# A change to a kernel

A Trainium2 kernel in raw Bass. Each change is traced through the code before it is run; then its result is given, and at the end why.

## The inputs

From the reference program:

~~~python
kernel_name = 'mk_conv_attn_hybrid_d2_conv_nhwc384_r4_f24f1f'
~~~

The reference program's inputs, by name, type and shape:

~~~text
x: float32 [32, 16, 16, 96]
L0_conv_w_qkv: float32 [96, 288]
L0_conv_b_qkv: float32 [288]
L0_conv_w_proj: float32 [96, 96]
L0_conv_b_proj: float32 [96]
L1_attn_qkv_w: float32 [96, 288]
L1_attn_qkv_b: float32 [288]
L1_attn_proj_w: float32 [96, 96]
L1_attn_proj_b: float32 [96]
L1_attn_lambda_k1: float32 [12, 8]
L1_attn_lambda_v1: float32 [12, 8]
L1_attn_lambda_k2: float32 [12, 8]
L1_attn_lambda_v2: float32 [12, 8]
L1_ffn_gate_w: float32 [96, 4]
L1_ffn_gate_b: float32 [4]
L1_ffn_w1: float32 [4, 96, 384]
L1_ffn_b1: float32 [4, 384]
L1_ffn_w2: float32 [4, 384, 96]
L1_ffn_b2: float32 [4, 96]
~~~

## The kernel

This version passes the check below. Parts that the changes do not touch are left out, as marked.

~~~python
from contextlib import ExitStack
import math
import numpy as np
# ... lines 4 to 9 stand in the diff
ACT = mybir.ActivationFunctionType
AX = mybir.AxisListType
B, HI, WI, C = 32, 16, 16, 96
WS = 8
NH, HD = 12, 8
T = WS * WS
TP = 2 * T
IM = 2
NB = B // IM
NI = HI * WI // TP
NP = IM * NI
N = IM * HI * WI
NIT = HI * WI
NW = N // T
NWI = NIT // T
HP = NH // 2
PARTS = 3
SLOTS = 6
KROWS = 2 * SLOTS * HD
MROWS = 2 * NH
# ... lines 30 to 33 left out
NE, HID = 4, 4 * C
CH = HID // 128
FT = 512
NFT = NB * N // FT
FP = FT // TP
NPA = NB * NP
VW = 32
def build(nc, x, w0, b0, wp0, bp0, w1a, b1a, wp1, bp1, lk1, lv1, lk2, lv2, gw, gb, ew1, eb1, ew2, eb2, out):
    with ExitStack() as ctx:
        def sb(name, shape, dt=F32):
            return ctx.enter_context(nc.sbuf_tensor(name, shape, dt))
        def sem(name):
            return ctx.enter_context(nc.semaphore(name))
        ident = sb("ident", [128, 128])
        group_mean = sb("group_mean", [C, C])
        head_of = sb("head_of", [C, NH])
        head_rows = sb("head_rows", [NH, C])
# ... lines 51 to 56 left out
        lower = sb("lower", [128, NE, NE])
        minus_half = sb("minus_half", [128, NP])
        ln_eps = sb("ln_eps", [128, NP])
        wqkv0 = sb("wqkv0", [C + 1, 3 * C])
# ... lines 61 to 66 stand in the diff
        wproj1 = sb("wproj1", [C, C])
        bproj1 = sb("bproj1", [C + 1, C])
        gate_w = sb("gate_w", [C + 1, NE])
        up_w = sb("up_w", [C + 1, NE, HID])
        down_w = sb("down_w", [128, NE, CH, C])
        down_b = sb("down_b", [C, NE])
        lam_in = sb("lam_in", [NH, 4, HD])
        lam_prod = sb("lam_prod", [NH, 2, HD])
        lam_sum = sb("lam_sum", [NH, 2])
        lam_exp = sb("lam_exp", [NH, 2])
        lam_dif = sb("lam_dif", [NH, 1])
        lam_keep = sb("lam_keep", [NH, 1])
        lam_col = sb("lam_col", [C, 1])
        t2_all = sb("t2_all", [128, NPA, C])
        h2T_all = sb("h2T_all", [C + 1, NB * N])
        scores = sb("scores", [128, NPA, NE])
# ... lines 83 to 99 left out
        q_packed = [sb1(f"q_packed{u}", [KROWS + MROWS, HP, N], BF16) for u in range(2)]
        k_packed = sb1("k_packed", [KROWS, HP, N], BF16)
        k_split = [sb1(f"k_split{u}", [KROWS + MROWS, HP, NW, 2, T], BF16) for u in range(2)]
        v_heads = [sb1(f"v_heads{u}", [128, NW, HP, VW]) for u in range(2)]
        neg_max = sb1("neg_max", [128, NH])
        neg_max_parts = sb1("neg_max_parts", [128, MROWS], BF16)
        probs = [sb1(f"probs{p}", [128, HP, TP]) for p in range(2)]
        o_sb = sb1("o_sb", [C, IM, 2 * NIT])
        o_rden = sb1("o_rden", [128, NI * NH])
        o_norm = sb1("o_norm", [128, NP * NH, HD])
# ... lines 110 to 131 left out
        g_shift = sb("g_shift", [128, NPA, NE])
        g_exp = sb("g_exp", [128, NPA, NE])
        g_sum = sb("g_sum", [128, NPA])
        g_rsum = sb("g_rsum", [128, NPA])
        g_prob = sb("g_prob", [128, NPA, NE])
        g_above = sb("g_above", [128, NPA, NE, NE])
        g_equal = sb("g_equal", [128, NPA, NE, NE])
        g_rank = sb("g_rank", [128, NPA * NE])
# ... lines 140 to 146 stand in the diff
        mix_dram = nc.dram_tensor("mix_dram", [NPA, NE, 128], F32, kind="Internal").ap()
        parts_dram = nc.dram_tensor("parts_dram", [2, 2, PARTS, C, N], BF16, kind="Internal").ap()
        ps = ctx.enter_context(nc.psum_tensor("ps", [128, 8, 512], F32))
# ... lines 150 to 155 left out
        v_ps = ps[:, FRONT, 0:NW * HP * HD].rearrange("p (w a d) -> p w a d", w=NW, d=HD)
        s_ps = ps[:, S_BANKS:S_BANKS + 2, 0:HP * T].rearrange("p b (h s) -> p b h s", s=T)
        pT_ps = ps[:, P_BANKS:P_BANKS + 2, 0:3 * TP]
        max_ps = ps[KROWS:KROWS + MROWS, P_BANKS, 3 * TP:3 * TP + TP // 2].bitcast(BF16)
        o_ps = ps[0:C, OUT_B, :]
        oT1_ps = ps[:, TAIL_A, 0:NI * NH * 16].rearrange("p (h d) -> p h d", d=16)
# ... lines 162 to 170 left out
        gate_ps = ps[:, TAIL_B, 0:NP * NE].rearrange("p (q e) -> p q e", q=NP)
        up_ps = [ps[:, n, :] for n in range(4)]
        down_ps = [ps[0:C, 4 + n, :] for n in range(2)]
# ... lines 174 to 176 left out
        experts_loaded = sem("experts_loaded")
# ... lines 178 to 181 left out
        mix_loaded = [sem(f"mix_loaded{u}") for u in range(2)]
# ... lines 183 to 185 left out
        consts_ready = sem("consts_ready")
# ... lines 187 to 193 left out
        lam_col_ready = sem("lam_col_ready")
        lam_col_copied = sem("lam_col_copied")
# ... lines 196 to 201 stand in the diff
        gn_stats_ready = sem("gn_stats_ready")
        gmean_ready = sem("gmean_ready")
# ... lines 204 to 268 left out
        h2T_kept = sem("h2T_kept")
        gate_ready = sem("gate_ready")
        gate_copied = sem("gate_copied")
        g_step = sem("g_step")
        g_shift_ready = sem("g_shift_ready")
        g_exp_ready = sem("g_exp_ready")
# ... lines 275 to 282 stand in the diff
        out_ready = sem("out_ready")
        blk = ctx.enter_context(nc.Block())
# ... lines 285 to 288 left out
        def is_first(t):
            return isinstance(t, int) and t == 0
        def after(k, u, n):
            return k + (u + n) // 2, (u + n) % 2
        def schedule(eng, iteration):
            def one(b):
                iteration(b // 2, b % 2, b + 2 < NB, b + 1 < NB, b < NB, 1 <= b <= NB, b >= 2)
            for b in range(2):
                one(b)
            with eng.Fori(1, NB // 2 - 1) as k:
                for u in range(2):
                    iteration(k, u, True, True, True, True, True)
            for b in range(NB - 2, NB + 2):
                one(b)
        @blk.sync
        def _(sp):
            def load(dst, src, s):
                sp.dma_start(dst, src).then_inc(s, 16)
            def load_block(dst, k, u, s):
                for im in range(IM):
                    for wr in range(NI):
                        for wc in range(2):
                            src = x[bass.ds(IM * (2 * k + u) + im, 1), wr * WS:(wr + 1) * WS, wc * WS:(wc + 1) * WS, :]
                            load(dst[wc * T:(wc + 1) * T, im * NI + wr, :], src.rearrange("b i j c -> (b i) j c"), s)
            def pack(k, u):
                n = nth(k, u)
                for s, part3 in enumerate((q_part3, k_part3)):
                    if s == 1:
                        if not is_first(k):
                            sp.wait_ge(shifted_ready, NP * (n - 2))
                        if not (is_first(k) and u == 0):
                            sp.wait_ge(k_split_ready, n - 1)
                    sp.wait_ge(part3, n)
                    sp.dma_start(parts_dram[u, s, :, :, :].rearrange("a c n -> c a n"), parts[s][:, :, :])\
                        .then_inc(parts_stored, 16)
                sp.wait_ge(parts_stored, 32 * n)
                half = SLOTS * HD
                for s, dst in enumerate((q_packed[u], k_packed)):
                    for part, slot, count in ((0, 0, 3), (1, 3, 2), (2, 5, 1)):
                        for odd in range(2):
                            src = parts_dram[u, s, :, odd * C // 2:(odd + 1) * C // 2, :]\
                                .rearrange("a (d h) n -> a d (h n)", d=HD)
                            src = src[part:part + 1].broadcast_to([count, HD, HP * N]) if s == 0 else src[0:count]
                            at = odd * half + slot * HD
                            load(dst[at:at + count * HD, :, :].rearrange("p h n -> p (h n)"), src, packed_loaded)
            load_block(x_in[0], 0, 0, x_loaded[0])
            load(wqkv0[0:C, :], w0, weights_loaded)
            load(wqkv0[C:C + 1, :], b0.rearrange("(a n) -> a n", a=1), weights_loaded)
            load_block(x_in[1], 0, 1, x_loaded[1])
            load(wproj0[0:C, :], wp0, weights_loaded)
            load(wproj0[C:C + 1, :], bp0.rearrange("(a n) -> a n", a=1), weights_loaded)
            load(wqkv1[0:C, :], w1a, weights_loaded)
            load(wqkv1[C:C + 1, :], b1a.rearrange("(a n) -> a n", a=1), weights_loaded)
            load(wproj1[:, :], wp1, weights_loaded)
            for n, a in enumerate((lk1, lv1, lk2, lv2)):
# ... lines 344 to 349 stand in the diff
            load(up_w[0:C, :, :], ew1.rearrange("e c n -> c e n"), experts_loaded)
            load(up_w[C:C + 1, :, :], eb1.rearrange("(a e) n -> a e n", a=1), experts_loaded)
            load(down_w[:, :, :, :].rearrange("p e c n -> p (e c) n"),
                 ew2.rearrange("e (c p) n -> p (e c) n", p=128), experts_loaded)
            sp.dma_start(down_b[:, :], eb2.rearrange("e n -> n e"), allow_slow_non_contiguous=True)\
                .then_inc(experts_loaded, 16)
            def fetch(k, u):
                met(sp)
                sp.wait_ge(x_kept, nth(k, u) - 2)
                sp.wait_ge(xT_ready, nth(k, u) - 2)
# ... lines 360 to 363 left out
            with sp.Fori(1, NB // 2 - 1) as k:
# ... lines 365 to 367 left out
            pack(NB // 2 - 1, 0)
            pack(NB // 2 - 1, 1)
            sp.wait_ge(mixT_copied, 1)
            mix_v = mix_dram.rearrange("(b t) e n -> (t e) b n", b=2)
            sp.dma_start(mix_v, mixT[:, :, :]).then_inc(mix_stored, 16)
            sp.wait_ge(mix_stored, 16)
            def load_mix(t, u):
                src = mix_dram[bass.ds(t * FP, FP), :, :].rearrange("(a t) e n -> a (t e n)", a=1)
                load(mix_rows[u][:, :, :, :].rearrange("p t e n -> p (t e n)"), src.broadcast_to([C, FP * NE * 128]),
                     mix_loaded[u])
            def store(k, u):
                sp.wait_ge(out_ready, nth(k, u))
                for im in range(2):
                    for wc in range(2):
                        for wr in range(2):
                            dst = out[bass.ds(2 * (2 * k + u) + im, 1), wr * WS:(wr + 1) * WS,
                                      wc * WS:(wc + 1) * WS, :]
                            sp.dma_start(dst.rearrange("b i j c -> (b i) j c"),
                                         out_sb[u][wc * T:(wc + 1) * T, im * NI + wr, :]).then_inc(out_stored[u], 16)
            load_mix(0, 0)
            load_mix(1, 1)
            for u in range(2):
                sp.wait_ge(scaled_step, 7 * (u + 1))
                load_mix(2 + u, u)
                store(0, u)
            with sp.Fori(1, NFT // 2 - 1) as k:
                for u in range(2):
                    sp.wait_ge(scaled_step, 7 * nth(k, u))
                    load_mix(2 * k + u + 2, u)
                    store(k, u)
            for u in range(2):
                store(NFT // 2 - 1, u)
            for u in range(2):
                sp.wait_ge(out_stored[u], 16 * 8 * (NFT // 2))
        @blk.gpsimd
        def _(pool):
# ... lines 404 to 409 left out
            pool.iota(offsets[:, :], pattern=[[-1, C]], base=0, channel_multiplier=1).then_inc(pool_const, 1)
# ... lines 411 to 414 left out
            def keep(t, view, pattern, base, mult, n):
                pool.affine_select(out=view, in_=view, compare_op=ALU.is_ge, fill=0.0, base=base,
                                   pattern=pattern, channel_multiplier=mult).then_inc(pool_const, 1)
            pool.affine_select(out=ident[:, :], in_=ident[:, :], compare_op=ALU.not_equal, fill=1.0, base=0,
                               pattern=[[-1, 128]], channel_multiplier=1).then_inc(pool_const, 1)
# ... lines 420 to 422 left out
            keep(head_of, head_of[:, :], [[-HD, NH]], 0, 1, 0)
            keep(head_rows, head_rows[:, :], [[1, C]], 0, -HD, 0)
            keep(block, blocks, [[-HD, NH], [0, HD]], 0, 1, 0)
            keep(lower, lower[:, :, :], [[1, NE], [-1, NE]], -1, 0, 0)
            keep(pair_rows, pair_rows[:, 0:1], [[0, 1]], KROWS // 2 - 1, -1, 0)
            keep(pair_rows, pair_rows[:, 1:2], [[0, 1]], -KROWS // 2, 1, 0)
            pool.wait_ge(pool_const, 18)
            keep(group_mean, groups, [[GC, C // GC], [0, GC]], GC - 1, -1, 0)
            keep(head_of, head_of[:, :], [[HD, NH]], HD - 1, -1, 0)
            keep(head_rows, head_rows[:, :], [[-1, C]], HD - 1, HD, 0)
            keep(block, blocks, [[HD, NH], [0, HD]], HD - 1, -1, 0)
            pool.wait_ge(pool_const, 22)
            pool.memset(xh[0][C:C + 1, :], 1.0).then_inc(consts_ready, 1)
            pool.memset(xh[1][C:C + 1, :], 1.0).then_inc(consts_ready, 1)
            pool.memset(oT_sb[C:C + 1, :], 1.0).then_inc(consts_ready, 1)
# ... lines 438 to 456 stand in the diff
                    .then_inc(gn_rstd_ready, 1)
            def third_part(k, u, s):
                pool.wait_ge((q_part2, k_part2)[s], nth(k, u))
                pool.tensor_tensor(parts[s][:, 2, :], rest[s][:, :], parts[s][:, 1, :], ALU.subtract)\
                    .then_inc((q_part3, k_part3)[s], 1)
            def ln_rstd(k, u, mv, var, rstd, mv_ready, var_ready, rstd_ready):
                pool.wait_ge(mv_ready, nth(k, u))
                pool.tensor_tensor(var[:, :], mv[:, :, 1], ln_eps[:, :], ALU.add).then_inc(var_ready, 1)
                pool.wait_ge(var_ready, nth(k, u))
                pool.tensor_tensor(rstd[:, :], var[:, :], minus_half[:, :], ALU.pow).then_inc(rstd_ready, 1)
            def iteration(k, u, norm, project, attend, tail_a, tail_b):
# ... lines 468 to 476 left out
                if tail_b:
                    kb, ub = after(k, u, -2)
                    pool.wait_ge(h2T_copied, nth(kb, ub))
                    pool.tensor_copy(h2T_all[0:C, bass.ds((2 * kb + ub) * N, N)], h2T[0:C, :]).then_inc(h2T_kept, 1)
            gn_rstd_of(0, 0)
# ... lines 482 to 488 stand in the diff
                pe.wait_ge(x_loaded[u], 16 * 2 * NP * (k + 1))
                pe.wait_ge(v_copied, 2 * (nth(k, u) - 1))
                for p in range(NP):
                    last = pe.transpose(xT_ps[:, p * TP:(p + 1) * TP], x_in[u][:, p, :], ident[:, :])
# ... lines 493 to 505 left out
            def v_proj(k, u, half):
# ... lines 507 to 510 left out
                for w in range(half * NWI, (half + 1) * NWI):
                    for odd in range(2):
                        last = pe.matmul(v_ps[odd * T:(odd + 1) * T, w, :, :], xh[u][:, w * T:(w + 1) * T],
                                         wv[:, :, odd, :], start=True, stop=True)
                last.then_inc(v_ready, 1)
            def scores_of(k, u, p):
# ... lines 517 to 521 left out
                for w2 in range(2):
                    w = 2 * p + w2
                    for hp in range(HP):
                        last = pe.matmul(s_ps[w2 * T:(w2 + 1) * T, hp // 3, 2 * (hp % 3):2 * (hp % 3) + 2, :],
                                         q_packed[u][0:KROWS, hp, w * T:(w + 1) * T],
                                         k_split[u][0:KROWS, hp, w, :, :], start=True, stop=True)
# ... lines 528 to 533 left out
            def shifted_scores(k, u, p):
                pe.wait_ge(max_packed, NP * (2 * k + u) + p + 1)
                for hp in range(HP):
# ... lines 537 to 587 left out
            def kv(k, u, im):
                pe.wait_ge(h1T_copied, nth(k, u))
                if im:
                    pe.wait_ge(gate_copied, nth(k, u) - 1)
# ... lines 592 to 622 left out
            def gate(k, u):
                pe.wait_ge(h2T_copied, nth(k, u))
                for p in range(NP):
                    last = pe.matmul(gate_ps[:, p, :], h2T[:, p * TP:(p + 1) * TP], gate_w[:, :],
                                     start=True, stop=True)
                last.then_inc(gate_ready, 1)
            def iteration(k, u, norm, project, attend, tail_a, tail_b):
                n, j, a, b = after(k, u, 2), after(k, u, 1), after(k, u, -1), after(k, u, -2)
                def when(there, step, *args):
                    if there:
                        step(*args)
# ... lines 634 to 668 left out
                when(tail_a, kv, *a, 1)
            pe.wait_ge(pool_const, 22)
            x_transpose(0, 0)
# ... lines 672 to 678 stand in the diff
            k_proj(0, 0)
            pe.wait_ge(lam_keep_ready, 1)
            pe.matmul(ps[0:C, TAIL_B, 0:1], head_rows[:, :], lam_keep[:, :], start=True, stop=True)\
                .then_inc(lam_col_ready, 1)
            v_proj(0, 0, 0)
            v_proj(0, 0, 1)
            x_transpose(0, 1)
            gmean(0, 1)
# ... lines 687 to 707 stand in the diff
                    pe.wait_ge(out_ready, t)
                for p in range(FP):
                    last = pe.transpose(final_ps[:, p, :], y_acc[u][:, p * TP:(p + 1) * TP], ident[0:C, 0:C])
                last.then_inc(final_ready, 1)
            def mix_transpose():
                pe.wait_ge(g_mix_ready, 1)
                for b in range(2):
                    last = pe.transpose(mixT_ps[:, b, :], g_mix[:, b * 128:(b + 1) * 128], ident[:, :])
# ... lines 716 to 738 stand in the diff
            def copy_xT(k, u):
                act.wait_ge(xT_ready, nth(k, u))
                act.wait_ge(xh_ready, nth(k, u) - 1)
                act.activation(xT[:, :], xT_ps, ACT.Copy).then_inc(xT_copied, 1)
            def first_part(k, u, s):
                act.wait_ge((q_ready, k_ready)[s], nth(k, u))
                act.wait_ge(parts_stored, 32 * (nth(k, u) - 1))
                act.activation(parts[s][:, 0, :], qk_ps, ACT.Copy).then_inc((q_part1, k_part1)[s], 1)
            def second_part(k, u, s):
                act.wait_ge((q_rest, k_rest)[s], nth(k, u))
                act.activation(parts[s][:, 1, :], rest[s][:, :], ACT.Copy).then_inc((q_part2, k_part2)[s], 1)
            def copy_v(k, u, half):
                act.wait_ge(v_ready, 2 * (2 * k + u) + half + 1)
                if not is_first(k):
                    act.wait_ge(pv_done, NP * (nth(k, u) - 2))
                ws = slice(half * NWI, (half + 1) * NWI)
                for odd in range(2):
                    last = act.activation(v_heads[u][odd * T:(odd + 1) * T, ws, :, odd * 16:odd * 16 + HD],
                                          v_ps[odd * T:(odd + 1) * T, ws, :, :], ACT.Copy)
                last.then_inc(v_copied, 1)
            def pack_max(k, u, p):
                act.wait_ge(max_ready, NP * (2 * k + u) + p + 1)
                act.activation(q_packed[u][KROWS:KROWS + MROWS, :, p * TP:(p + 1) * TP],
                               max_ps.unsqueeze(1).broadcast_to([MROWS, HP, TP]), ACT.Copy).then_inc(max_packed, 1)
            def exp_probs(k, u, p):
                done = NP * (2 * k + u) + p
                act.wait_ge(shifted_ready, done + 1)
                if not (is_first(k) and u == 0 and p < 2):
# ... lines 767 to 769 left out
            def copy_o(k, u, im):
                done = IM * (2 * k + u) + im
                act.wait_ge(pv_done, NI * (done + 1))
                if not (is_first(k) and u == 0):
                    act.wait_ge(oT1_ready, done - 1)
                act.activation(o_sb[:, im, :], o_ps, ACT.Copy).then_inc(o_copied, 1)
            def copy_oT(k, u):
                act.wait_ge(oT2_ready, nth(k, u))
                act.wait_ge(y0_ready, nth(k, u) - 1)
                act.activation(oT_sb[0:C, :], oT2_ps, ACT.Copy).then_inc(oT_copied, 1)
            def copy_h1T(k, u):
                act.wait_ge(h1T_ready, nth(k, u))
                if not is_first(k):
                    act.wait_ge(y1_ready, nth(k, u) - 2)
                act.activation(h1T[u][0:C, :], h1T_ps, ACT.Copy).then_inc(h1T_copied, 1)
            def keep_x(k, u):
# ... lines 786 to 788 left out
                act.activation(x_res[u][:, :, :], x_in[u][:, :, :], ACT.Copy).then_inc(x_kept, 1)
# ... lines 790 to 796 left out
            def copy_aproj(k, u):
                act.wait_ge(aproj_ready, nth(k, u))
                act.wait_ge(fold_ready, nth(k, u) - 1)
                act.activation(attn_proj[:, :, :], aproj_ps, ACT.Copy).then_inc(aproj_copied, 1)
            def copy_h2T(k, u):
                act.wait_ge(h2T_ready, nth(k, u))
                act.wait_ge(gate_ready, nth(k, u) - 1)
                act.wait_ge(h2T_kept, nth(k, u) - 1)
                act.activation(h2T[0:C, :], h2T_ps, ACT.Copy).then_inc(h2T_copied, 1)
            def iteration(k, u, norm, project, attend, tail_a, tail_b):
                n, j, a, b = after(k, u, 2), after(k, u, 1), after(k, u, -1), after(k, u, -2)
                def when(there, step, *args):
                    if there:
                        step(*args)
# ... lines 811 to 843 left out
            act.activation(wq1T[:, :], ps[0:C, TAIL_A, 0:C + 1], ACT.Copy, scale=SCALE).then_inc(wq1T_copied, 1)
# ... lines 845 to 847 left out
            keep_x(0, 0)
            copy_xT(0, 1)
# ... lines 850 to 864 stand in the diff
                dve.wait_ge(xT_copied, nth(k, u))
                for im in range(IM):
# ... lines 867 to 873 left out
            def gn_spread_of(k, u):
# ... lines 875 to 877 left out
                dve.tensor_tensor(gn_dif[:, :], gn_mv[:, :, 0], gn_mean[:, :], ALU.subtract).then_inc(gn_dif_ready, 1)
                dve.wait_ge(gn_dif_ready, nth(k, u))
                dve.tensor_tensor(gn_sq[:, :], gn_dif[:, :], gn_dif[:, :], ALU.mult).then_inc(gn_sq_ready, 1)
                dve.wait_ge(gn_sq_ready, nth(k, u))
                dve.tensor_tensor(gn_spread[:, :], gn_sq[:, :], gn_mv[:, :, 1], ALU.add).then_inc(spread_ready, 1)
            def gn_var_of(k, u):
                dve.wait_ge(gvar_ready, nth(k, u))
                dve.tensor_scalar(gn_var[:, :], gvar_ps, GN_EPS, None, ALU.add).then_inc(gn_var_ready, 1)
            def gn_apply(k, u):
                dve.wait_ge(gn_rstd_ready, nth(k, u))
                if not is_first(k):
                    dve.wait_ge(v_ready, 2 * (nth(k, u) - 2))
                for im in range(IM):
                    cols = slice(im * NIT, (im + 1) * NIT)
                    last = dve.tensor_scalar(xh[u][0:C, cols], xT[:, cols], gn_mean[:, im:im + 1],
                                             gn_rstd[:, im:im + 1], ALU.subtract, ALU.mult)
                last.then_inc(xh_ready, 1)
            def rest_of(k, u, s):
                dve.wait_ge((q_part1, k_part1)[s], nth(k, u))
                dve.wait_ge((q_part3, k_part3)[s], nth(k, u) - 1)
                dve.tensor_tensor(rest[s][:, :], qk_ps, parts[s][:, 0, :], ALU.subtract)\
                    .then_inc((q_rest, k_rest)[s], 1)
            def split_keys(k, u):
                dve.wait_ge(packed_loaded, 16 * 12 * nth(k, u))
                if not is_first(k):
                    dve.wait_ge(shifted_ready, NP * (nth(k, u) - 2))
                src = k_packed[:, :, :].rearrange("p h (w s) -> p (h w) s", s=T)
                dst = k_split[u][0:KROWS, :, :, :, :].rearrange("p h w b s -> p (h w) b s")
                for odd in range(2):
                    last = dve.tensor_scalar(dst[:, :, odd, :], src, pair_rows[:, odd:odd + 1], None, ALU.mult)
                last.then_inc(k_split_ready, 1)
            def maxima(k, u, p):
# ... lines 910 to 915 left out
                dve.tensor_copy(neg_max_parts[:, 0:NH], neg_max[:, :]).then_inc(max_part1, 1)
# ... lines 917 to 928 left out
            def residual1(k, u):
                dve.wait_ge(y0_ready, nth(k, u))
                dve.wait_ge(x_kept, nth(k, u))
                dve.tensor_tensor(t1[u][:, :, :], y0_ps, x_res[u][:, :, :], ALU.add).then_inc(t1_ready, 1)
# ... lines 933 to 961 left out
            def mask_attn(k, u):
                dve.wait_ge(attn_ready, nth(k, u))
                dve.wait_ge(aproj_ready, nth(k, u) - 1)
                dve.tensor_tensor(attn_sb[:, :, :], attn_ps, attn_mask[:, :].unsqueeze(1).broadcast_to([C, IM, C]),
                                  ALU.mult).then_inc(attn_masked, 1)
            def copy_fold(k, u):
                dve.wait_ge(fold_ready, nth(k, u))
                dve.wait_ge(y1_ready, nth(k, u) - 1)
                dve.tensor_tensor(fold_w[:, :, :], fold_ps, bproj1[:, :].unsqueeze(1).broadcast_to([C + 1, IM, C]),
                                  ALU.add).then_inc(fold_copied, 1)
            def residual2(k, u):
                pair = (2 * k + u) * NP
                dve.wait_ge(y1_ready, nth(k, u))
                dve.tensor_tensor(t2_all[:, bass.ds(pair, NP), :], y1_ps, t1[u][:, :, :], ALU.add).then_inc(t2_ready, 1)
# ... lines 976 to 985 left out
            def norm2(k, u):
# ... lines 987 to 989 left out
                for p in range(NP):
                    last = dve.tensor_scalar(h2[:, p, :],
                                             t2_all[:, bass.ds(pair + p, 1), :].rearrange("p a c -> p (a c)"),
                                             ln2_mv[:, p, 0:1], ln2_rstd[:, p:p + 1], ALU.subtract, ALU.mult)
                last.then_inc(h2_ready, 1)
            def copy_gate(k, u):
                dve.wait_ge(gate_ready, nth(k, u))
                dve.tensor_copy(scores[:, bass.ds((2 * k + u) * NP, NP), :], gate_ps).then_inc(gate_copied, 1)
            def iteration(k, u, norm, project, attend, tail_a, tail_b):
                n, j, a, b = after(k, u, 2), after(k, u, 1), after(k, u, -1), after(k, u, -2)
                def when(there, step, *args):
                    if there:
                        step(*args)
# ... lines 1003 to 1030 left out
            for u in range(2):
                for odd in range(2):
                    last = dve.memset(v_heads[u][odd * T:(odd + 1) * T, :, :, odd * 16 + HD:odd * 16 + HD + 1], 1.0)
                last.then_inc(zeros_set, 1)
            dve.wait_ge(pool_const, 22)
# ... lines 1036 to 1042 stand in the diff
            for s in range(2):
                last = dve.tensor_copy(wqk0[:, s, :].rearrange("p (b d a) -> p b d a", b=2, d=HD),
                                       wqkv0[:, s * C:(s + 1) * C].rearrange("p (a b d) -> p b d a", b=2, d=HD))
# ... lines 1046 to 1050 left out
            dve.tensor_tensor(offsets_sq[:, :], offsets_f[:, :], offsets_f[:, :], ALU.mult).then_inc(offs_sq_ready, 1)
            dve.wait_ge(weights_loaded, 16 * 14)
            dve.tensor_tensor(lam_prod[:, :, :], lam_in[:, 0:4:2, :], lam_in[:, 1:4:2, :], ALU.mult)\
                .then_inc(setup_step, 1)
            dve.wait_ge(setup_step, 4)
            dve.tensor_reduce(lam_sum[:, :], lam_prod[:, :, :], AX.X, ALU.add).then_inc(lam_sums, 1)
            dve.wait_ge(lam_exps, 1)
            dve.tensor_tensor(lam_dif[:, :], lam_exp[:, 1:2], lam_exp[:, 0:1], ALU.subtract).then_inc(setup_step, 1)
            dve.wait_ge(setup_step, 5)
            dve.tensor_scalar(lam_keep[:, :], lam_dif[:, :], 1.0 - LAMBDA_INIT, None, ALU.add)\
# ... lines 1061 to 1065 left out
            dve.scalar_tensor_tensor(attn_mask[:, :], gauss[:, :], lam_col[:, 0:1], block[:, :], ALU.mult, ALU.mult)\
                .then_inc(setup_step, 1)
            dve.wait_ge(setup_step, 6)
            gn_stats_of(0, 1)
# ... lines 1070 to 1076 stand in the diff
            def link(ins):
                steps[0] += 1
                ins.then_inc(g_step, 1)
                dve.wait_ge(g_step, steps[0])
            def over_experts(v):
                return v.unsqueeze(2).broadcast_to([128, NPA, NE])
            dve.wait_ge(gate_copied, NB)
            link(dve.tensor_reduce(g_max[:, :], scores[:, :, :], AX.X, ALU.max))
            dve.tensor_tensor(g_shift[:, :, :], scores[:, :, :], over_experts(g_max[:, :]), ALU.subtract)\
                .then_inc(g_shift_ready, 1)
            dve.wait_ge(g_exp_ready, 1)
            link(dve.tensor_reduce(g_sum[:, :], g_exp[:, :, :], AX.X, ALU.add))
            link(dve.reciprocal(g_rsum[:, :], g_sum[:, :]))
            link(dve.tensor_tensor(g_prob[:, :, :], g_exp[:, :, :], over_experts(g_rsum[:, :]), ALU.mult))
            others = g_prob[:, :, :].unsqueeze(2).broadcast_to([128, NPA, NE, NE])
            own = g_prob[:, :, :].unsqueeze(3).broadcast_to([128, NPA, NE, NE])
# ... lines 1093 to 1096 left out
            low = lower[:, :, :].rearrange("p a b -> p (a b)").unsqueeze(1).broadcast_to([128, NPA, NE * NE])
            link(dve.tensor_tensor(ge, ge, low, ALU.mult))
            link(dve.tensor_tensor(ga, ga, ge, ALU.add))
            link(dve.tensor_reduce(g_rank[:, :], g_above[:, :, :, :].rearrange("p n a b -> p (n a) b"), AX.X, ALU.add))
            probs_flat = g_prob[:, :, :].rearrange("p n e -> p (n e)")
            link(dve.scalar_tensor_tensor(g_mix[:, :], g_rank[:, :], 1.5, probs_flat, ALU.is_lt, ALU.mult))
            mix3 = g_mix[:, :].rearrange("p (n e) -> p n e", e=NE)
            link(dve.tensor_reduce(g_sum[:, :], mix3, AX.X, ALU.add))
            link(dve.tensor_scalar(g_sum[:, :], g_sum[:, :], 1e-9, None, ALU.add))
            link(dve.reciprocal(g_rsum[:, :], g_sum[:, :]))
            dve.tensor_tensor(mix3, mix3, over_experts(g_rsum[:, :]), ALU.mult).then_inc(g_mix_ready, 1)
# ... lines 1108 to 1145 stand in the diff
        'L1_attn_lambda_v2', 'L1_ffn_gate_w', 'L1_ffn_gate_b', 'L1_ffn_w1', 'L1_ffn_b1', 'L1_ffn_w2', 'L1_ffn_b2']
_OUT = ((B, HI, WI, C), 'float32')
def kernel(**inputs):
# ... lines 1149 to 1160 left out
~~~

## The check

Each version is built for the chip and then run in the instruction-level simulator with its race detector on. The run must end, and the outputs must be finite and agree with the reference within bounds. A version can fail by a data race, a semaphore race, a deadlock, NaN or inf, wrong values, a read of memory that it has not written, or a refusal by the build. The simulator fills memory that was never written with NaN and refuses most reads of bytes that still belong to an earlier tile. The race detector takes semaphore waits and drains, with what follows from them, as order. Queue order serves between TensorE's matmuls and transposes, except in the row-tile case below; on another engine it does not order a compute instruction's write after an earlier compute instruction's read, whatever the distance. It also counts as data races, when nothing orders them, two engines on one PSUM bank and 32-partition quadrant, reads included; two matmuls from different row tiles of one tiling mode into one bank and quadrant; and two Pool instructions in which different Q7 cores both read or both write the same 16 partitions, the cores being counted from each operand's start partition. A wait on an engine's compute instruction covers its earlier compute instructions. Most reads of SBUF or PSUM bytes last written under another tensor's name are refused, padding included.

## Change 1, to the kernel above

~~~diff
--- before.py
+++ after.py
@@ -4,6 +4,7 @@
 import concourse.bass as bass
 from concourse import mybir
 F32 = mybir.dt.float32
+F32R = mybir.dt.float32r
 I32 = mybir.dt.int32
 BF16 = mybir.dt.bfloat16
 ALU = mybir.AluOpType
@@ -61,6 +62,7 @@
         wqk0 = sb("wqk0", [C + 1, 2, C])
         ident_b = sb("ident_b", [128, 128], BF16)
         pair_rows = sb("pair_rows", [KROWS, 2])
+        head_keys = sb("head_keys", [MROWS, HP, 2, T], BF16)
         wproj0 = sb("wproj0", [C + 1, C])
         wqkv1 = sb("wqkv1", [C + 1, 3 * C])
         wq1T = sb("wq1T", [C, C + 1])
@@ -140,7 +142,11 @@
         g_mix = sb("g_mix", [128, NPA * NE])
         mixT = sb("mixT", [128, 2, 128])
         mix_rows = [sb(f"mix_rows{u}", [C, FP, NE, 128]) for u in range(2)]
+        up_parts = [sb(f"up_part{n}", [C + 1, NE, HID], F32R) for n in range(2)]
+        down_parts = [sb(f"down_part{n}", [128, NE, CH, C], F32R) for n in range(2)]
+        in_parts = [[sb(f"in_part{n}_{u}", [C + 1, FT], F32R) for n in range(2)] for u in range(2)]
         hidden = [sb(f"hidden{n}", [128, FT]) for n in range(4)]
+        hidden_parts = [[sb(f"hidden_part{p}_{n}", [128, FT], F32R) for p in range(2)] for n in range(4)]
         y_scaled = sb("y_scaled", [C, FT])
         y_acc = [sb(f"y_acc{u}", [C, FT]) for u in range(2)]
         out_sb = [sb(f"out_sb{u}", [128, FP, C]) for u in range(2)]
@@ -196,6 +202,8 @@
         wq1T_copied = sem("wq1T_copied")
         wqk0_ready = sem("wqk0_ready")
         kpad_step = sem("kpad_step")
+        kpad_loaded = sem("kpad_loaded")
+        h2T_ones = sem("h2T_ones")
         xT_ready = sem("xT_ready")
         xT_copied = sem("xT_copied")
         gn_stat_step = sem("gn_stat_step")
@@ -275,8 +283,14 @@
         g_mix_ready = sem("g_mix_ready")
         mixT_ready = sem("mixT_ready")
         mixT_copied = sem("mixT_copied")
+        weight_part1 = sem("weight_part1")
+        weight_part2 = sem("weight_part2")
+        in_part1 = sem("in_part1")
+        in_part2 = sem("in_part2")
         up_ready = sem("up_ready")
-        gelu_ready = sem("gelu_ready")
+        hidden_ready = sem("hidden_ready")
+        hidden_part1 = sem("hidden_part1")
+        hidden_part2 = sem("hidden_part2")
         down_done = sem("down_done")
         scaled_step = sem("scaled_step")
         final_ready = sem("final_ready")
@@ -344,6 +358,12 @@
                 load(lam_in[:, n, :], a, weights_loaded)
             load(gate_w[0:C, :], gw, weights_loaded)
             load(gate_w[C:C + 1, :], gb.rearrange("(a n) -> a n", a=1), weights_loaded)
+            sp.wait_ge(kpad_step, 3)
+            for u in range(2):
+                for hp in range(HP):
+                    one = head_keys[:, hp, :, :].rearrange("p b s -> p (b s)").unsqueeze(1)
+                    load(k_split[u][KROWS:KROWS + MROWS, hp, :, :, :].rearrange("p w b s -> p w (b s)"),
+                         one.broadcast_to([MROWS, NW, 2 * T]), kpad_loaded)
             sp.wait_ge(zeros_set, 3)
             load(bproj1[C:C + 1, :], bp1.rearrange("(a n) -> a n", a=1), weights_loaded)
             pack(0, 0)
@@ -438,19 +458,12 @@
             pool.memset(h1T[0][C:C + 1, :], 1.0).then_inc(consts_ready, 1)
             pool.memset(h1T[1][C:C + 1, :], 1.0).then_inc(consts_ready, 1)
             pool.memset(h2T[C:C + 1, :], 1.0).then_inc(consts_ready, 1)
-            for u in range(2):
-                rows = k_split[u][KROWS:KROWS + MROWS, :, :, :, :].rearrange("p a w b s -> p a w (b s)")
-                pool.memset(rows, 0.0).then_inc(kpad_step, 1)
+            pool.memset(head_keys[:, :, :, :], 0.0).then_inc(kpad_step, 1)
             for part in range(2):
-                pool.wait_ge(kpad_step, 2 * (part + 1))
-                for u in range(2):
-                    for hp in range(HP):
-                        one = k_split[u][KROWS:KROWS + MROWS, hp, :, :, :]
-                        last = pool.affine_select(out=one, in_=one, compare_op=ALU.not_equal, fill=1.0,
-                                                  base=-2 * hp - part * NH, pattern=[[0, NW], [-1, 2], [0, T]],
-                                                  channel_multiplier=1)
-                    last.then_inc(kpad_step, 1)
-            pool.memset(h2T_all[C:C + 1, :], 1.0).then_inc(consts_ready, 1)
+                pool.wait_ge(kpad_step, part + 1)
+                pool.affine_select(out=head_keys[:, :, :, :], in_=head_keys[:, :, :, :], compare_op=ALU.not_equal,
+                                   fill=1.0, base=-part * NH, pattern=[[-2, HP], [-1, 2], [0, T]],
+                                   channel_multiplier=1).then_inc(kpad_step, 1)
             def gn_rstd_of(k, u):
                 pool.wait_ge(gn_var_ready, nth(k, u))
                 pool.tensor_tensor(gn_rstd[:, :], gn_var[:, :], minus_half[0:C, 0:IM], ALU.pow)\
@@ -482,7 +495,27 @@
             third_part(0, 0, 0)
             third_part(0, 0, 1)
             gn_rstd_of(0, 1)
+            pool.memset(h2T_all[C:C + 1, :], 1.0).then_inc(h2T_ones, 1)
             schedule(pool, iteration)
+            pool.wait_ge(experts_loaded, 16 * 4)
+            pool.wait_ge(h2T_kept, NB)
+            pool.wait_ge(gate_copied, NB)
+            for n, (w, w_parts) in enumerate(((up_w, up_parts), (down_w, down_parts))):
+                w, first, second = [v[:].rearrange(("p e n -> p (e n)", "p e c n -> p (e c n)")[n])
+                                    for v in (w, *w_parts)]
+                pool.tensor_copy(first, w).then_inc(weight_part1, 1)
+                pool.wait_ge(weight_part1, n + 1)
+                pool.tensor_tensor(second, w, first.bitcast(F32), ALU.subtract).then_inc(weight_part2, 1)
+            def input_parts(t, u):
+                first, second = in_parts[u]
+                pool.wait_ge(in_part1, t + 1)
+                pool.tensor_tensor(second[:, :], h2T_all[:, bass.ds(t * FT, FT)], first[:, :].bitcast(F32),
+                                   ALU.subtract).then_inc(in_part2, 1)
+            input_parts(0, 0)
+            input_parts(1, 1)
+            with pool.Fori(1, NFT // 2) as k:
+                for u in range(2):
+                    input_parts(2 * k + u, u)
         @blk.tensor
         def _(pe):
             def x_transpose(k, u):
@@ -672,7 +705,7 @@
             gmean(0, 0)
             gvar(0, 0)
             pe.wait_ge(weights_loaded, 16 * 14)
-            pe.wait_ge(consts_ready, 7)
+            pe.wait_ge(consts_ready, 6)
             pe.wait_ge(wqk0_ready, 1)
             pe.transpose(ps[0:C, TAIL_A, 0:C + 1], wqkv1[:, 0:C], ident[0:C + 1, 0:C + 1]).then_inc(wq1T_ready, 1)
             q_proj(0, 0)
@@ -687,21 +720,28 @@
             gvar(0, 1)
             pe.wait_ge(wq1T_copied, 1)
             pe.wait_ge(lam_col_copied, 1)
+            pe.wait_ge(kpad_loaded, 16 * 2 * HP)
             schedule(pe, iteration)
-            def up(t, n):
+            def product(out, w_parts, x_parts, start, stop):
+                pe.matmul(out, w_parts[0], x_parts[0], start=start, stop=False)
+                pe.matmul(out, w_parts[1], x_parts[0], start=False, stop=False)
+                return pe.matmul(out, w_parts[0], x_parts[1], start=False, stop=stop)
+            def up(t, u, n):
                 e, c = n // CH, n % CH
+                if n == 0:
+                    pe.wait_ge(in_part2, t + 1)
                 if n >= 4 or not is_first(t):
-                    pe.wait_ge(gelu_ready, t * NE * CH + n - 3)
-                pe.matmul(up_ps[n % 4], up_w[:, e, c * 128:(c + 1) * 128], h2T_all[:, bass.ds(t * FT, FT)],
-                          start=True, stop=True).then_inc(up_ready, 1)
+                    pe.wait_ge(hidden_part1, t * NE * CH + n - 3)
+                product(up_ps[n % 4], [w[:, e, c * 128:(c + 1) * 128] for w in up_parts],
+                        [h[:, :] for h in in_parts[u]], True, True).then_inc(up_ready, 1)
             def down(t, n):
                 e, c = n // CH, n % CH
-                pe.wait_ge(gelu_ready, t * NE * CH + n + 1)
+                pe.wait_ge(hidden_part2, t * NE * CH + n + 1)
                 if c == 0 and (e >= 2 or not is_first(t)):
                     step = (1, 2, 4, 6)[(e + 2) % 4]
                     pe.wait_ge(scaled_step, 7 * t + step - (7 if e < 2 else 0))
-                pe.matmul(down_ps[e % 2], down_w[:, e, c, :], hidden[n % 4][:, :], start=c == 0, stop=c == CH - 1)\
-                    .then_inc(down_done, 1)
+                product(down_ps[e % 2], [w[:, e, c, :] for w in down_parts], [h[:, :] for h in hidden_parts[n % 4]],
+                        c == 0, c == CH - 1).then_inc(down_done, 1)
             def final(t, u):
                 pe.wait_ge(scaled_step, 7 * (t + 1))
                 if not is_first(t):
@@ -716,23 +756,24 @@
                 last.then_inc(mixT_ready, 1)
             def tile(t, u, first):
                 for n in range(NE * CH):
-                    up(t, n)
+                    up(t, u, n)
                     if n >= 2:
                         down(t, n - 2)
+                    elif not first:
+                        down(t - 1, n - 2 + NE * CH)
                     if n == 5 and first:
                         mix_transpose()
                     elif n == 5:
                         final(t - 1, 1 - u)
-                down(t, NE * CH - 2)
-                down(t, NE * CH - 1)
-            pe.wait_ge(experts_loaded, 16 * 4)
-            pe.wait_ge(h2T_kept, NB)
+            pe.wait_ge(weight_part2, 2)
             pe.wait_ge(gate_copied, NB)
             tile(0, 0, True)
             tile(1, 1, False)
             with pe.Fori(1, NFT // 2) as k:
                 for u in range(2):
                     tile(2 * k + u, u, False)
+            down(NFT - 1, NE * CH - 2)
+            down(NFT - 1, NE * CH - 1)
             final(NFT - 1, 1)
         @blk.scalar
         def _(act):
@@ -850,15 +891,30 @@
             schedule(act, iteration)
             act.wait_ge(g_shift_ready, 1)
             act.activation(g_exp[:, :, :], g_shift[:, :, :], ACT.Exp).then_inc(g_exp_ready, 1)
-            def gelus(t):
+            def input_part(t, u):
+                if not (isinstance(t, int) and t < 2):
+                    act.wait_ge(up_ready, (t - 1) * NE * CH)
+                act.activation(in_parts[u][0][:, :], h2T_all[:, bass.ds(t * FT, FT)], ACT.Copy).then_inc(in_part1, 1)
+            def tile(t, u):
                 for n in range(NE * CH):
                     act.wait_ge(up_ready, t * NE * CH + n + 1)
                     if n >= 4 or not is_first(t):
                         act.wait_ge(down_done, t * NE * CH + n - 3)
-                    act.activation(hidden[n % 4][:, :], up_ps[n % 4], ACT.Gelu).then_inc(gelu_ready, 1)
-            gelus(0)
-            with act.Fori(1, NFT) as t:
-                gelus(t)
+                    act.activation(hidden[n % 4][:, :], up_ps[n % 4], ACT.Gelu).then_inc(hidden_ready, 1)
+                    act.activation(hidden_parts[n % 4][0][:, :], up_ps[n % 4], ACT.Gelu).then_inc(hidden_part1, 1)
+                    if n == 3 and not (isinstance(t, int) and (t == 0 or t == NFT - 1)):
+                        input_part(t + 1, 1 - u)
+            act.wait_ge(h2T_kept, NB)
+            act.wait_ge(h2T_ones, 1)
+            input_part(0, 0)
+            input_part(1, 1)
+            tile(0, 0)
+            tile(1, 1)
+            with act.Fori(1, NFT // 2 - 1) as k:
+                for u in range(2):
+                    tile(2 * k + u, u)
+            tile(NFT - 2, 0)
+            tile(NFT - 1, 1)
         @blk.vector
         def _(dve):
             def gn_stats_of(k, u):
@@ -1036,7 +1092,7 @@
             gn_stats_of(0, 0)
             gn_spread_of(0, 0)
             gn_var_of(0, 0)
-            dve.wait_ge(consts_ready, 7)
+            dve.wait_ge(consts_ready, 6)
             gn_apply(0, 0)
             dve.tensor_copy(ident_b[:, :], ident[:, :])
             dve.wait_ge(weights_loaded, 16 * 14)
@@ -1070,7 +1126,6 @@
             gn_spread_of(0, 1)
             gn_var_of(0, 1)
             gn_apply(0, 1)
-            dve.wait_ge(kpad_step, 6)
             split_keys(0, 0)
             schedule(dve, iteration)
             steps = [0]
@@ -1108,38 +1163,48 @@
             dve.wait_ge(mixT_ready, 1)
             dve.tensor_copy(mixT[:, :, :], mixT_ps).then_inc(mixT_copied, 1)
             dve.wait_ge(experts_loaded, 16 * 4)
-            def mix_tile(t, k, u):
+            def mix_expert(t, k, u, e):
                 acc = y_acc[u][:, :].rearrange("p (t n) -> p t n", n=TP)
                 scaled = y_scaled[:, :].rearrange("p (t n) -> p t n", n=TP)
-                dve.wait_ge(mix_loaded[u], 16 * (k + 1))
-                step = 0
-                for e in range(NE):
-                    dve.wait_ge(down_done, (t * NE + e + 1) * CH)
-                    if e == 0 and (not isinstance(t, int) or t >= 2):
-                        dve.wait_ge(final_ready, t - 1)
-                    dve.scalar_tensor_tensor(acc if e == 0 else scaled,
-                                             down_ps[e % 2].rearrange("p (t n) -> p t n", n=TP), down_b[:, e:e + 1],
-                                             mix_rows[u][:, :, e, :], ALU.add, ALU.mult).then_inc(scaled_step, 1)
-                    step += 1
-                    if e:
-                        dve.wait_ge(scaled_step, 7 * t + step)
-                        dve.tensor_tensor(acc, acc, scaled, ALU.add).then_inc(scaled_step, 1)
-                        step += 1
-                        dve.wait_ge(scaled_step, 7 * t + step)
+                if e == 0:
+                    dve.wait_ge(mix_loaded[u], 16 * (k + 1))
+                dve.wait_ge(down_done, (t * NE + e + 1) * CH)
+                if e == 0 and (not isinstance(t, int) or t >= 2):
+                    dve.wait_ge(final_ready, t - 1)
+                dve.scalar_tensor_tensor(acc if e == 0 else scaled,
+                                         down_ps[e % 2].rearrange("p (t n) -> p t n", n=TP), down_b[:, e:e + 1],
+                                         mix_rows[u][:, :, e, :], ALU.add, ALU.mult).then_inc(scaled_step, 1)
+                if e:
+                    dve.wait_ge(scaled_step, 7 * t + 2 * e)
+                    dve.tensor_tensor(acc, acc, scaled, ALU.add).then_inc(scaled_step, 1)
+                    dve.wait_ge(scaled_step, 7 * t + 2 * e + 1)
             def finish_tile(t, k, u):
                 dve.wait_ge(final_ready, t + 1)
                 if not isinstance(t, int) or t >= 2:
                     dve.wait_ge(out_stored[u], 16 * 8 * k)
                 dve.tensor_tensor(out_sb[u][:, :, :], final_ps, t2_all[:, bass.ds(t * FP, FP), :], ALU.add)\
                     .then_inc(out_ready, 1)
-            mix_tile(0, 0, 0)
-            finish_tile(0, 0, 0)
-            mix_tile(1, 0, 1)
+            def tile(t, k, u, first):
+                for n in range(NE * CH):
+                    dve.wait_ge(hidden_part1, t * NE * CH + n + 1)
+                    dve.wait_ge(hidden_ready, t * NE * CH + n + 1)
+                    if n >= 4 or not is_first(t):
+                        dve.wait_ge(down_done, t * NE * CH + n - 3)
+                    dve.tensor_tensor(hidden_parts[n % 4][1][:, :], hidden[n % 4][:, :],
+                                      hidden_parts[n % 4][0][:, :].bitcast(F32), ALU.subtract)\
+                        .then_inc(hidden_part2, 1)
+                    if n % CH == 1 and n > 1:
+                        mix_expert(t, k, u, n // CH - 1)
+                    elif n == 1 and not first:
+                        mix_expert(t - 1, k - 1 + u, 1 - u, NE - 1)
+                    if n == 8 and not first:
+                        finish_tile(t - 1, k - 1 + u, 1 - u)
+            tile(0, 0, 0, True)
+            tile(1, 0, 1, False)
             with dve.Fori(1, NFT // 2) as k:
-                finish_tile(2 * k - 1, k - 1, 1)
-                mix_tile(2 * k, k, 0)
-                finish_tile(2 * k, k, 0)
-                mix_tile(2 * k + 1, k, 1)
+                for u in range(2):
+                    tile(2 * k + u, k, u, False)
+            mix_expert(NFT - 1, NFT // 2 - 1, 1, NE - 1)
             finish_tile(NFT - 1, NFT // 2 - 1, 1)
 _INS = ['x', 'L0_conv_w_qkv', 'L0_conv_b_qkv', 'L0_conv_w_proj', 'L0_conv_b_proj', 'L1_attn_qkv_w', 'L1_attn_qkv_b',
         'L1_attn_proj_w', 'L1_attn_proj_b', 'L1_attn_lambda_k1', 'L1_attn_lambda_v1', 'L1_attn_lambda_k2',
~~~

### Trace

1. The hunks in order.
 - F32R is added as a dtype name.
 - `head_keys` [24, 6, 2, 64] BF16 is added.
 - `up_parts`, `down_parts`, `in_parts` and `hidden_parts` are added, all F32R.
 - Semaphores `kpad_loaded`, `h2T_ones`, `weight_part1/2`, `in_part1/2`, `hidden_ready` and `hidden_part1/2` are added; `gelu_ready` goes.
 - SP: 12 loads from `head_keys` into `k_split` rows 96 to 119.
 - Pool: the pattern is built once; the `h2T_all` ones row is set later; after the schedule come the weight splits and `input_parts`.
 - PE: `consts_ready` 7 becomes 6; a `kpad_loaded` wait is added; `product` makes three matmuls; `tile` carries two downs into the next tile.
 - ACT: `input_part`, and two Gelus per chunk.
 - DVE: the `consts_ready` count changes and the `kpad_step` wait goes; `mix_tile` becomes `mix_expert`; the new `tile` writes `hidden_parts[..][1]`.

2. Key padding. `pool.memset(head_keys...)` takes `kpad_step` to 1. Part 0 waits for 1 and gives 2; part 1 waits for 2 and gives 3. SP waits for 3, so the loads read finished bytes. The select value is p - 12·part - 2·hp - b, zero at p = 2hp + b + 12·part, as in the removed code. The loads number 2·6 = 12, or 192 increments, and PE waits `16 * 2 * HP` = 192 before `schedule`. The DVE split writes rows 0 to 95 only, disjoint from rows 96 to 119, so the removed DVE wait costs nothing. Closed.

3. Constants. The remaining `consts_ready` increments are xh[0], xh[1], oT_sb, h1T[0], h1T[1] and h2T, six, matching both waits of 6. The `h2T_all` ones row now signals `h2T_ones`; ACT waits on it before `input_part(0, 0)`, and Pool reads that row only after `in_part1`. The order holds.

4. Could ACT write `in_parts` too early? ACT passes `act.wait_ge(g_shift_ready, 1)` first, which follows DVE's `gate_copied` NB, then waits `h2T_kept` NB. `in_parts[u][0]` for tile t+1 is rewritten at n = 3 of tile t, after `up_ready` t·12, meaning that every up of tile t-1 is done. Pool's read of that buffer came before `in_part2`, which those ups waited on. Pool's write of the second half follows `in_part1`. No gap here.

5. Weight splits. `weight_part1` reaches 1 then 2, and each subtraction waits for its own copy. PE waits `weight_part2` 2. Pool waits `experts_loaded` 64 first, matching the four loads. Operands are all SBUF, so Pool may touch them. The first part is written as F32R and read back by bitcast under the same tensor name.

6. Accumulation flags. `product` starts the group on its first matmul and stops on the third; for down, start is c == 0 and stop is c == 2. Up uses banks 0 to 3, down 4 and 5. One group is open per bank, so no clearing of another group's bits, the hazard the Trainium skill describes on its PSUM page, arises.

7. Rotation of hidden buffers. For chunk n, ACT and DVE both wait `down_done` 12t + n - 3, the completion of down(n-4). That down waited `hidden_part2` n-3, so DVE's reads of `hidden[n % 4]` are also over. Up's bank reuse waits `hidden_part1` 12t + n - 3, the second Gelu of chunk n-4, which covers the first. Closed.

8. Scaled counts. Expert 0 gives 1; experts 1 to 3 give 2,3, 4,5 and 6,7. `7 * t + 2 * e` and `7 * t + 2 * e + 1` match. PE's `(1, 2, 4, 6)` still names the read of the same down bank two experts earlier. At a middle trip t = 2: expert 3 of tile 1 runs at DVE n = 1 and waits `down_done` 24; PE issues down(1, 11) after up(2, 1), with `hidden_part2` 24 already given by tile 1. `final(1, 1)` at PE n = 5 waits `scaled_step` 14, and `finish_tile` at DVE n = 8 waits `final_ready` 2. This steady state flows.

9. First trip, PE. After `weight_part2` and `gate_copied`, `tile(0, 0, True)` runs. n = 0: up(0, 0), which needs `in_part2` 1 from ACT and Pool. n = 1: up(0, 1), and `first` skips the carried down. n = 2: up(0, 2), then down(0, 0), whose line is `pe.wait_ge(hidden_part2, t * NE * CH + n + 1)`, a wait for 1. The mix transposes come only later: `if n == 5 and first: mix_transpose()`.

10. First trip, DVE. Who raises `hidden_part2`? Only the subtraction in DVE's `tile`. Before `tile(0, 0, 0, True)` the DVE stream has `g_mix_ready`, then `dve.wait_ge(mixT_ready, 1)`, the `mixT` copy, and the `experts_loaded` wait. `mixT_ready` is raised only by `last.then_inc(mixT_ready, 1)` in `mix_transpose`, called only at n = 5 of PE's first tile.

11. Can either wait be met otherwise? PE stops at n = 2 with `hidden_part2` = 0, and each engine has one instruction stream, so n = 5 is not reached. DVE stops at `mixT_ready` = 0, so no subtraction is issued. In the removed code down waited on `gelu_ready`, raised by ACT, so PE could reach n = 5 while DVE waited. ACT now makes the Gelus for chunks 0 to 2 and stops for `up_ready` 4; SP stops for `mixT_copied`; Pool stops for a third `in_part1`, since ACT's first in-loop `input_part` is far ahead. None of them raises the two missing semaphores. The cycle is closed, on every schedule, and the deciding lines are all printed.

12. Weighing. The key padding, splits, flags and rotations close. The one finding is PE waiting on DVE's first `hidden_part2` while DVE waits on PE's `mixT_ready`. It is certain and does not depend on timing. The space total cannot be formed because allocations are left out; a build refusal of the F32R operands is only a small possibility. The forecast is a run that never ends.

Verdict before the run: it deadlocks (chance of passing: 2 in 100).

### Result

The version deadlocked.

~~~text
DeadlockException: Deadlock detected!
simulate(): machine quiescent with 43 timeline(s) still parked — deadlock:
  core 0 I-2481: parked on SemWait { wait: SyncWait { sync_type: semaphore, id: 214, ant_name: Some("hidden_part2"), wait_mode: sem_ge_imm, wait_value: Some(1), wait_reg: None }, receive_overhead_ns: 29 }
  core 0 I-2502: parked on Dev
~~~

## Trying a fix

Steps 9 to 11 found this: I-2481 is parked on `hidden_part2` at wait value 1, PE's wait in `down(0, 0)`. The entry for I-2502 is cut after "Dev". A repair must issue `mix_transpose` before that first down, so that DVE can pass `mixT_ready` to its subtractions.

~~~diff
--- before.py
+++ after.py
@@ -762,5 +762,5 @@
                     elif not first:
                         down(t - 1, n - 2 + NE * CH)
-                    if n == 5 and first:
+                    if n == 1 and first:
                         mix_transpose()
                     elif n == 5:
~~~

At n = 1 of the first tile PE has issued no down, and `g_mix_ready` needs only DVE and ACT work that does not wait on experts. DVE then gets `mixT_ready`, copies `mixT` and starts its subtractions, so `down(0, 0)` can pass. The bank of `mixT_ps` is left out but was likely outside the expert banks already. The later counts close when recounted; a fault of values or of F32R operands that the deadlock hid is the main remaining risk. Chance of passing: 85 in 100.

The patched version was refused by the build.

~~~text
ValueError: I-2512: sem-ge-imm wait on semaphore #218 (out_ready) compares with -1, which the hardware reads as unsigned 4294967295. A wait value must be between 0 and 2147483647.
  line 1224, in kernel: r = run_bass_kernel_spmd(nc, [arrays], core_ids=[0])
~~~

### A second try, on top of the first

The first patch fell short, and the build refused it before anything ran, so the first cause stands but is untested. The branch `if n == 1 and first:` is followed by `elif n == 5:`. Before the patch the first tile took the upper branch at n = 5; now it falls to the lower one and calls `final(t - 1, 1 - u)` with t = 0. In `final`, t is then -1, `is_first(-1)` is false, and `pe.wait_ge(out_ready, t)` gets -1, the value named for I-2512 on semaphore #218. Its `scaled_step` wait would be for 0, which is legal, so the message names `out_ready`. The repair has to keep `final` out of the first tile while the mix transposes stay at n = 1. The condition on the lower branch is the place; the other callers pass later tiles.

~~~diff
--- before.py
+++ after.py
@@ -764,5 +764,5 @@
                     if n == 1 and first:
                         mix_transpose()
-                    elif n == 5:
+                    elif n == 5 and not first:
                         final(t - 1, 1 - u)
             pe.wait_ge(weight_part2, 2)
~~~

The first tile now calls only `mix_transpose`, at n = 1, and `final(0, 0)` comes from tile 1 with `scaled_step` 7 and no `out_ready` wait. The smallest `out_ready` value on PE is 1, for `final(1, 1)`. Nothing new is added to the order. The untested risk is what the deadlock hid: values under the split products or a race at a left-out view; the counts recounted from the printed lines close. Chance of passing: 87 in 100.

The patched version passed the check.

The pass confirms that the cycle is gone and that outputs agree with the reference; the patched version was not run on a chip. The patch cures the fault. PE now waits for `g_mix_ready` right after up(0, 1), so up(0, 2) and the first downs come behind that wait; the kernel before the change could issue four downs ahead of it. The first try's "needs only DVE and ACT work" is false: `gate_copied` rests on PE's gates. Its "must" is too strong: DVE's `mixT_ready` wait and copy could follow its n = 3 subtraction. Its "The later counts close when recounted" is false too: the first patch called `final` with t = -1, which made the refused wait. The bank remark guessed at left-out lines.

## Why change 1 failed

The rule comes from the code: a wait whose only increment lies behind a wait on the waiter's own later instruction never ends. Before the change, down's signal came from ACT, which did not depend on DVE's mix copy. A chip would hang too (not run): the Trainium skill's page on hangs lists unsatisfiable semaphore waits as a cause. The refusal adds a rule: a changed `if` condition hands the cases it drops to its `elif`, wherever that condition holds.

The trace in hindsight. The forecast was right, and steps 9 to 11 decided it.

The small doubt in step 12 about a build refusal of the F32R operands is settled, since the simulator ran the failing version until it stopped. The patched version keeps the key padding, splits, product flags and buffer rotation that steps 2 to 7 closed, and it passed with them. Step 12's space total rested on left-out allocations, and the build found the room.

To carry over. When a change moves the signal that a queue waits on to another engine, list the waits that this engine must pass before its first increment, and check that none depends on a later instruction of the waiting queue, first trip above all.
